# A change to a kernel

A Trainium2 kernel in raw Bass. Each change is traced through the code before it is run; then its result is given, and at the end why.

## The inputs

From the reference program:

~~~python
kernel_name = 'mk_recurrent_d2_jaxref_r8_273d60'
~~~

The reference program's inputs, by name, type and shape:

~~~text
L0_attn_x: float32 [2, 1024, 128]
L0_attn_w_qkv: float32 [128, 3072]
L0_attn_b_qkv: float32 [3072]
L0_attn_w_out: float32 [1024, 128]
L0_attn_b_out: float32 [128]
L0_ffn_router_w: float32 [128, 16]
L0_ffn_router_bias: float32 [16]
L0_ffn_expert_gate_w: float32 [15, 128, 64]
L0_ffn_expert_up_w: float32 [15, 128, 64]
L0_ffn_expert_down_w: float32 [15, 64, 128]
L0_ffn_conv_w: float32 [64, 128, 3]
L0_ffn_shared_up_w: float32 [128, 64]
L0_ffn_shared_down_w: float32 [64, 128]
L1_attn_gamma: float32 [128]
L1_attn_w_qkv: float32 [128, 3072]
L1_attn_w_out: float32 [1024, 128]
L1_ffn_w1_w: float32 [512, 128]
L1_ffn_w1_s: float32 [512]
L1_ffn_w2_w: float32 [512, 128]
L1_ffn_w2_s: float32 [512]
L1_ffn_h1_w: float32 [512, 512]
L1_ffn_h1_s: float32 [512]
L1_ffn_h2_w: float32 [512, 512]
L1_ffn_h2_s: float32 [512]
L1_ffn_w3_w: float32 [128, 512]
L1_ffn_w3_s: float32 [128]
~~~

## The kernel

This version passes the check below. Parts that the changes do not touch are left out, as marked.

~~~python
import math
from contextlib import ExitStack
import concourse.bass as bass
from concourse import mybir
F32 = mybir.dt.float32
F32R = mybir.dt.float32r
ACT = mybir.ActivationFunctionType
ALU = mybir.AluOpType
AX_X = mybir.AxisListType.X
P = 128
SEQS, LEN = 2, 1024
TOKENS = SEQS * LEN
CH = 512
CHUNKS = TOKENS // CH
HALVES = LEN // CH
HEADS, HD = 16, 64
PAIRS = HEADS // 2
STEPS = SEQS * PAIRS
KT = LEN // P
TT = CH // P
# ... lines 21 to 23 left out
HID = 512
HT = HID // P
# ... lines 26 to 34 left out
KB = 1024
W_QK = 2 * P
# ... lines 37 to 40 left out
    def sb(self, name, shape, dt=F32):
        return self.ctx.enter_context(self.nc.sbuf_tensor(self.tag + name, shape, dt))
# ... lines 43 to 51 left out
        self.nc, self.at, self.tag = nc, -(-start // 32) * 32, tag
    def sb(self, name, shape, dt=F32):
        t = self.nc.alloc_sbuf_tensor_at(self.tag + name, shape, dt, offset=self.at)
        self.at += -(-4 * math.prod(shape[1:]) // 32) * 32
        return t
# ... lines 57 to 60 left out
def load_queries(act, a, w, s_bq):
    for s in range(SEQS):
        rows = slice(HD * s, HD * s + HD)
        for odd in range(2):
            of = slice(HD * odd, HD * odd + HD)
# ... lines 66 to 74 left out
def first_norm(nc, c, a, x, xn, eps, weights_t, moe_raw, moe_w, sel_raw, sel, w, room, at, banks,
# ... lines 76 to 100 left out
        at.sem(n) for n in ("s_ident", "s_cols", "s_wq", "s_wo0", "s_mask0", "s_bq", "s_bk", "s_bv", "s_pos", "s_l", "s_raw"))
# ... lines 102 to 105 left out
        at.sem(n) for n in ("s_logits", "s_lg", "s_whi0", "s_parts", "s_route", "s_rex", "s_turn", "s_wt", "s_pad"))
    ORDER = [half + seq * HALVES for half in range(HALVES) for seq in range(SEQS)]
    E = slice(0, EXPERTS)
    SPLIT = (1, 3, 5, 7, 9, 11, 13, 14)
    PARTS = len(SPLIT)
# ... lines 111 to 119 left out
    TILES = (slice(0, 1), slice(1, TT))
    bank = [banks[:, n, :] for n in (6, 7)]
# ... lines 122 to 126 left out
    def sync(sp):
        tokens = a["x"].rearrange("k (s n) -> k s n", s=SEQS)
# ... lines 129 to 195 left out
    def tensor(pe, i):
        if i not in MEAN and i != VAR and i not in SPREAD and i != LOGITS and i not in TURNED:
            return
        if i == 0:
            pe.wait_ge(s_cur, 1)
        elif i == 1:
            bank_free(pe, 0)
        else:
            pe.wait_ge(s_oc, 2 * (i - 2) + 1)
        if i in MEAN:
            tensor_mean(pe, MEAN[i], bank[0])
        elif i == VAR:
            for p in (2, 3):
                tensor_var(pe, p, bank[0][:, p % 2 * TT:p % 2 * TT + TT])
        elif i in SPREAD:
            pe.wait_ge(s_rs, 3)
            tensor_spread(pe, SPREAD[i], bank[0])
        elif i == LOGITS:
            pe.wait_ge(s_l, 32)
            pe.wait_ge(s_cur, CHUNKS)
            for t in range(ALL):
                first = HALO + t % TT * P
                mm = pe.matmul(bank[0][:, t * EXPERTS:(t + 1) * EXPERTS], xn[:, t // TT, first:first + P], rw[:, :],
                               start=True, stop=True)
            mm.then_inc(s_logits, 1)
        else:
            pe.wait_ge(s_route, ROUTE["lo"])
            k = TURNED[i]
            for t in range(TT):
                mm = pe.transpose(bank[0][:, tile(t)], cm[:, k * TT + t, :], c.ident[:, :])
            mm.then_inc(s_turn, 1)
    def bank_free(pe, i):
        if i in MEAN:
            pe.wait_ge(s_cen, MEAN[i] + 1)
        elif i == VAR:
            pe.wait_ge(s_sd, 3)
        elif i in SPREAD:
            pe.wait_ge(s_cur, SPREAD[i] + 1)
        elif i == LOGITS:
            pe.wait_ge(s_lg, 1)
        elif i in TURNED:
            pe.wait_ge(s_wt, TURNED[i] + 1)
# ... lines 238 to 249 left out
    def scalar(act, i):
# ... lines 251 to 259 left out
        elif i in TURNED:
            k = TURNED[i]
            act.wait_ge(s_turn, k + 1)
            act.activation(weights_t[:, k, :], bank[0], ACT.Copy).then_inc(s_wt, 1)
    def vector_centre(dve, p):
        dve.wait_ge(s_mean, p + 1)
        dve.wait_ge(s_cur, 2)
        dve.tensor_tensor(centred[:, p % 2, :], x[:, ORDER[p], :], bank[0], ALU.subtract).then_inc(s_cen, 1)
    def vector_norm(dve, p):
        dve.wait_ge(s_spread, p + 1)
        dve.tensor_tensor(xn[:, ORDER[p], HALO:], centred[:, p % 2, :], bank[0], ALU.mult).then_inc(s_cur, 1)
# ... lines 271 to 278 left out
    def vector_inverse(dve, p):
        dve.wait_ge(s_sd, p + 1)
        dve.reciprocal(inverse[:, :, TILES[p]], norm[:, :, TILES[p]]).then_inc(s_rs, 1)
# ... lines 282 to 285 left out
    def vector_end(dve, i):
# ... lines 287 to 293 left out
        elif i == LOGITS:
            dve.wait_ge(s_logits, 1)
            dve.tensor_tensor(lg[:, :, :], bank[0][:, 0:ALL * EXPERTS].rearrange("r (k t n) -> r k (t n)", k=CHUNKS, n=EXPERTS),
                              rb[:, :, :].rearrange("p t n -> p (t n)").unsqueeze(1).to_broadcast([P, CHUNKS, TT * EXPERTS]),
                              ALU.add).then_inc(s_lg, 1)
    def vector(dve, i):
# ... lines 300 to 304 left out
        elif i == LOGITS + 2:
# ... lines 306 to 311 left out
            dve.tensor_tensor(pr[:, :, E], ex[:, :, :], wide(rsm), ALU.mult).then_inc(s_route, 1)
# ... lines 313 to 325 left out
        elif i == LOGITS + 4:
            dve.reduce_sum(two[:, :], m8[:, :, 0:2], AX_X).then_inc(s_route, 1)
            dve.wait_ge(s_route, ROUTE["two"])
            dve.tensor_scalar(two_eps[:, :], two[:, :], 1e-6, None, ALU.add).then_inc(s_route, 1)
# ... lines 330 to 333 left out
            dve.tensor_tensor(wt[:, :, :], mask[:, :, :], pr[:, :, E], ALU.mult).then_inc(s_route, 1)
        elif i == LOGITS + 5:
            dve.wait_ge(s_route, ROUTE["wt"])
            dve.tensor_tensor(cw[:, :, :], wt[:, :, :], wide(rtwo), ALU.mult).then_inc(s_route, 1)
# ... lines 338 to 343 left out
    def gpsimd_begin(pool):
        pool.memset(c.mean[:, :], 1.0 / P)
        pool.memset(eps[:, :], LN_EPS).then_inc(s_fill, 1)
# ... lines 347 to 370 left out
    s.sync, s.bank_free = sync, bank_free
# ... lines 372 to 377 left out
    s.s_cols, s.s_parts, s.PARTS = s_cols, s_parts, PARTS
    return s
def head_attention(nc, c, xn, w, f, room, at, banks, s_oc):
    s = Const()
    BLK = 128
    BLOCKS = LEN // BLK
    GROUPS, G = 8, 8
    TURN = GROUPS * G
# ... lines 386 to 410 left out
    s_score, s_mul, s_red, s_vt, s_vtc, s_wide, s_o = (
        at.sem(n) for n in ("s_score", "s_mul", "s_red", "s_vt", "s_vtc", "s_wide", "s_o"))
    s_top, s_sub, s_ex, s_sum, s_rec, s_prob, s_pt, s_ptc, s_y, s_yc = (
        at.sem(n) for n in ("s_top", "s_sub", "s_ex", "s_sum", "s_rec", "s_prob", "s_pt", "s_ptc", "s_y", "s_yc"))
# ... lines 415 to 424 left out
    def tensor_project(pe, b, u):
        n = b * UNITS + u
        if u == 0 and b in (0, 1, TT):
            pe.wait_ge(f.s_cur, {0: 1, 1: 2, TT: CHUNKS}[b])
# ... lines 429 to 452 left out
    def tensor_scores(pe, i, half):
# ... lines 454 to 459 left out
        if half == 1 and i >= 1:
            pe.wait_ge(s_mul, 2 * i)
            if i >= 2:
                pe.wait_ge(s_ptc, i - 1)
        for g in range(GROUPS // 2):
            of = i % 2 * GROUPS + half * GROUPS // 2 + g
# ... lines 466 to 469 left out
    def tensor_values(pe, i, half):
        if half == 0:
            if i % 2 == 0:
                pe.wait_ge(s_vo, (i // 2 + 1) * QU)
            pe.wait_ge(s_mul, 2 * i + 1)
# ... lines 475 to 477 left out
    def tensor_turn(pe, n):
        pe.wait_ge(s_prob, n + 1)
        pe.wait_ge(s_mul, 2 * min(n + 2, TURNS))
# ... lines 481 to 517 left out
    def tensor(pe, i):
        tensor_scores(pe, i, 0)
        tensor_scores(pe, i, 1)
        for b, u in units(i, (0, 1)):
            tensor_project(pe, b, u)
        for quarter in range(4):
            if i >= 2:
                tensor_out(pe, i - 2, quarter // 2, quarter % 2)
            for b, u in units(i, (2 + quarter,)):
                tensor_project(pe, b, u)
        tensor_values(pe, i, 0)
        tensor_values(pe, i, 1)
        if i >= 1:
            tensor_turn(pe, i - 1)
        f.tensor(pe, i)
        if i >= 2:
            tensor_y(pe, i - 2)
# ... lines 535 to 555 left out
    def vector_same(dve, i, half):
        dve.wait_ge(s_score, 2 * i + half + 1)
        dve.tensor_tensor(sm[half][:, :, :, :], s_ps[half][:, :, :].rearrange("r s (g h t) -> r (s g) h t", g=GROUPS // 2, t=G),
                          same[:, :, :].unsqueeze(1).to_broadcast([P, SEQS * GROUPS // 2, HEADS, G]), ALU.mult)\
           .then_inc(s_mul, 1)
    def vector_reduce(dve, i, half):
        dve.wait_ge(s_mul, 2 * i + half + 1)
        if i >= 2:
            dve.wait_ge(s_sub, i - 1)
        of = slice(half * GROUPS // 2, half * GROUPS // 2 + GROUPS // 2)
# ... lines 566 to 581 left out
    def vector(dve, i):
        n = i - 1
        vector_same(dve, i, 0)
        vector_same(dve, i, 1)
        for b, u in units(i, (0, 1)):
            vector_project(dve, b, u)
        if 0 <= n:
            dve.wait_ge(s_ex, n + 1)
            dve.reduce_sum(total[n % 2][:, :, :], by_group(ex[n % 2]), AX_X).then_inc(s_sum, 1)
            dve.wait_ge(s_sum, n + 1)
            dve.reciprocal(rtotal[n % 2][:, :, :], total[n % 2][:, :, :]).then_inc(s_rec, 1)
        for b, u in units(i, (2, 3, 4) if i % 2 else ()):
            vector_project(dve, b, u)
        vector_reduce(dve, i, 0)
        for b, u in units(i, (5,) if i % 2 else ()):
            vector_project(dve, b, u)
        vector_reduce(dve, i, 1)
        dve.wait_ge(s_red, 2 * i + 2)
        dve.reduce_max(top[i % 2][:, :, :], by_group(sc[i % 2]), AX_X).then_inc(s_top, 1)
        f.vector(dve, i)
        for b, u in units(i, () if i % 2 else (4, 5)):
            vector_project(dve, b, u)
        f.vector_end(dve, i)
    def vector_last(dve):
        n = TURNS - 1
        dve.wait_ge(s_top, n + 1)
        dve.tensor_tensor(ex[n % 2][:, :, :, :], sc[n % 2][:, :, :, :], over_heads(top[n % 2]), ALU.subtract)\
           .then_inc(s_sub, 1)
        dve.wait_ge(s_ex, n + 1)
        dve.reduce_sum(total[n % 2][:, :, :], by_group(ex[n % 2]), AX_X).then_inc(s_sum, 1)
        dve.wait_ge(s_sum, n + 1)
        dve.reciprocal(rtotal[n % 2][:, :, :], total[n % 2][:, :, :]).then_inc(s_rec, 1)
        dve.wait_ge(s_rec, n + 1)
        dve.wait_ge(s_pt, n - 1)
        dve.tensor_tensor(prob[n % 2][:, :, :, :], ex[n % 2][:, :, :, :], over_heads(rtotal[n % 2]), ALU.mult)\
           .then_inc(s_prob, 1)
# ... lines 618 to 641 left out
    def scalar_exp(act, n):
        act.wait_ge(s_sub, n + 1)
        act.activation(ex[n % 2][:, :, :, :], ex[n % 2][:, :, :, :], ACT.Exp, scale=SCALE).then_inc(s_ex, 1)
# ... lines 645 to 649 left out
    def scalar_y(act, n):
        act.wait_ge(s_y, n + 1)
        tokens = c.y[:, :].rearrange("r (s b o g t) -> r s b o g t", s=SEQS, t=G, g=GROUPS, o=BLK // TURN)
# ... lines 653 to 675 left out
    def gpsimd_keys(pool, b, j):
# ... lines 677 to 681 left out
        pool.tensor_tensor(kb[:, heads, :], w.pos[:, b * BLK:b * BLK + BLK].unsqueeze(1).to_broadcast([P, UNIT, BLK]),
                           w.bk[:, heads].unsqueeze(2).to_broadcast([P, UNIT, BLK]), ALU.add).then_inc(s_kb, 1)
# ... lines 684 to 718 left out
    s.vector_begin, s.vector, s.vector_last = vector_begin, vector, vector_last
# ... lines 720 to 725 left out
def experts(nc, c, f, head, x, xn, xr, xr_hi, xr_lo, eps, weights_t, moe_w, sel, at, only, keep):
    s = Const()
    banks = at.banks(*((n, [P, CH]) for n in ("g_ps0", "u_ps0", "g_ps1", "u_ps1", "w_ps0", "w_ps1", "y_ps", "n_ps")))
    g_ps, u_ps, w_ps = ([banks[i][:, :] for i in of] for of in ((0, 2), (1, 3), (4, 5)))
    y_ps, n_ps = (t[:, :] for t in banks[6:])
    x_hi, x_lo = ([only.sb(f"xm_{part}{i}", [P, HALO + CH], F32R) for i in range(2)] for part in ("hi", "lo"))
    sg, su = ([only.sb(f"{n}{i}", [P, CH]) for i in range(2)] for n in ("sg", "su"))
# ... lines 733 to 739 stand in the diff
    s_g, s_u, s_w, s_sg, s_su, s_h, s_hhi, s_hlo, s_y = (
        at.sem(n) for n in ("s_g", "s_u", "s_w", "s_sg", "s_su", "s_h", "s_hhi", "s_hlo", "s_y"))
    s_xhi, s_xlo, s_w8, s_own, s_sum, s_gate, s_gated, s_new = (
        at.sem(n) for n in ("s_xhi", "s_xlo", "s_w8", "s_own", "s_sum", "s_gate", "s_gated", "s_new"))
    s_mean, s_cen, s_sq, s_var, s_sd, s_rs, s_spread, s_xn = (
        at.sem(n) for n in ("s_mean", "s_cen", "s_sq", "s_var", "s_sd", "s_rs", "s_spread", "s_xn"))
    s_rsq, s_rvar, s_rsd, s_rclip, s_rrs, s_rspread, s_xr, s_xrhi, s_xrlo = (
        at.sem(n) for n in ("s_rsq", "s_rvar", "s_rsd", "s_rclip", "s_rrs", "s_rspread", "s_xr", "s_xrhi", "s_xrlo"))
    s_gcol = at.sem("s_gcol")
    ALL = CHUNKS * EPAIRS
    LAST = CHUNKS - 1
    NORMS = ("sum", "gate", "gated", "new", "mean", "cen", "sq", "var", "sd", "rs", "spread", "xn",
             "rsq", "rvar", "rsd", "rclip", "rrs", "rspread", "xr", "xr_hi", "xr_lo")
    NORMS_AT = ((), (0, 3), (3, 4), (4, 7), (7, 10), (10, 13), (13, 17), (17, 21))
    def norms(n):
        if n < EPAIRS or n >= ALL:
            return 0, ()
        return n // EPAIRS - 1, NORMS[slice(*NORMS_AT[n % EPAIRS])] if n % EPAIRS else ()
    def gates(kn):
        return (n_ps, n_ps) if kn < LAST else (gate[:, :], new[:, :])
# ... lines 760 to 792 left out
    def scalar_norm(act, kn, name):
        if name == "gate":
# ... lines 795 to 799 left out
            act.activation(gates(kn)[0], res[:, :], ACT.Silu).then_inc(s_gate, 1)
# ... lines 801 to 803 left out
        elif name == "sd":
            act.wait_ge(s_var, kn + 1)
            act.activation(norm[:, :], n_ps[:, 0:TT], ACT.Sqrt, bias=eps[:, :]).then_inc(s_sd, 1)
# ... lines 807 to 815 left out
    def vector_norm(dve, kn, name):
        if name == "sum":
            dve.wait_ge(s_y, (kn + 1) * EPAIRS)
            dve.wait_ge(s_own, kn + 1)
            dve.tensor_tensor(res[:, :], own[:, :], y_ps, ALU.add).then_inc(s_sum, 1)
        elif name == "gated":
            dve.wait_ge(s_gate, kn + 1)
            dve.scalar_tensor_tensor(out=gates(kn)[1], in0=c.y[:, kn * CH:kn * CH + CH], scalar=c.cols[:, 0:1],
                                     in1=gates(kn)[0], op0=ALU.add, op1=ALU.mult).then_inc(s_gated, 1)
        elif name == "new":
            dve.wait_ge(s_gated, kn + 1)
            dve.tensor_tensor(x[:, kn, :], x[:, kn, :], gates(kn)[1], ALU.add).then_inc(s_new, 1)
# ... lines 828 to 833 left out
        elif name == "xn":
            dve.wait_ge(s_spread, kn + 1)
            dve.tensor_tensor(xn[:, kn, now], centred[:, :], n_ps, ALU.mult).then_inc(s_xn, 1)
# ... lines 837 to 842 left out
        elif name == "xr":
            dve.wait_ge(s_gcol, 1)
            dve.wait_ge(s_rspread, kn + 1)
            dve.scalar_tensor_tensor(out=xr[:, kn, :], in0=xn[:, kn, now], scalar=gcol[:, :], in1=n_ps,
                                     op0=ALU.mult, op1=ALU.mult).then_inc(s_xr, 1)
# ... lines 848 to 851 left out
    def tensor_gates(pe, n):
        def product(to, w, e, k, cut, first, last):
            hi, lo = hi_lo(w, e)
            pe.matmul(to, hi, x_hi[k % 2][:, cut], start=first, stop=False)
            pe.matmul(to, lo, x_hi[k % 2][:, cut], start=False, stop=False)
            return pe.matmul(to, hi, x_lo[k % 2][:, cut], start=False, stop=last)
# ... lines 858 to 860 left out
        if n == 0:
            pe.wait_ge(f.s_parts, f.PARTS)
# ... lines 863 to 866 left out
        mm = product(g_ps[n % 2], "wg", e, k, now, True, e < EPAIRS - 1)
# ... lines 868 to 873 left out
        product(u_ps[n % 2], "wu", e, k, now, True, True).then_inc(s_u, 1)
# ... lines 875 to 883 left out
    def tensor(pe, n):
        k, e = n // EPAIRS, n % EPAIRS
        after_y = e == 0 and k
        if n < ALL:
            tensor_gates(pe, n)
            if not after_y:
                tensor_weights(pe, n)
        t = n - 2
        if 0 <= t < ALL:
            k_y, e_y = t // EPAIRS, t % EPAIRS
            if t == 0:
                pe.wait_ge(head.s_oc, 2 * head.TURNS - 1)
            if e_y == 0 and k_y:
                pe.wait_ge(s_sum, k_y)
            pe.wait_ge(s_hlo, t + 1)
            hi, lo = hi_lo("wd", e_y)
            r = t % RING
            pe.matmul(y_ps, hi, h_hi[r][:, :], start=e_y == 0, stop=False)
            pe.matmul(y_ps, lo, h_hi[r][:, :], start=False, stop=False)
            pe.matmul(y_ps, hi, h_lo[r][:, :], start=False, stop=e_y == EPAIRS - 1).then_inc(s_y, 1)
        if n < ALL and after_y:
            tensor_weights(pe, n)
        kn, names = norms(n)
        for name in names:
            tensor_norm(pe, kn, name)
        if n < ALL and e == EPAIRS - 1:
            pe.wait_ge(s_h, n)
            pe.matmul(w_ps[0], sel[:, EPAIRS * P:], weights_t[:, k, :], start=True, stop=True).then_inc(s_w8, 1)
    def scalar_x(act):
        act.activation(x_hi[0][:, :], xn[:, 0, :], ACT.Copy).then_inc(s_xhi, 1)
    def scalar(act, n):
        k, e = n // EPAIRS, n % EPAIRS
        if n < ALL:
# ... lines 917 to 919 left out
            act.activation(sg[n % 2][:, :], g_ps[n % 2], ACT.Silu).then_inc(s_sg, 1)
# ... lines 921 to 934 left out
    def vector_x(dve):
        dve.wait_ge(s_xhi, 1)
        dve.tensor_tensor(x_lo[0][:, :], xn[:, 0, :], x_hi[0][:, :].bitcast(F32), ALU.subtract).then_inc(s_xlo, 1)
    def vector(dve, n):
        k, e = n // EPAIRS, n % EPAIRS
        if n == 0:
            dve.wait_ge(f.s_cols, 16)
            dve.tensor_scalar(gcol[:, :], c.cols[:, 1:2], 1.0, float(P) ** 0.5, ALU.add, ALU.mult).then_inc(s_gcol, 1)
        dve.wait_ge(s_u, n + 1)
        dve.wait_ge(s_sg, n + 1)
        dve.tensor_tensor(su[n % 2][:, :], sg[n % 2][:, :], u_ps[n % 2], ALU.mult).then_inc(s_su, 1)
        if n >= RING:
            dve.wait_ge(s_hlo, n - RING + 1)
        dve.wait_ge(s_w, n + 1)
        dve.wait_ge(s_su, n + 1)
        dve.tensor_tensor(h[n % RING][:, :], su[n % 2][:, :], w_ps[n % 2], ALU.mult).then_inc(s_h, 1)
        if e == EPAIRS - 1:
            if k:
                dve.wait_ge(s_sum, k)
            dve.wait_ge(s_w8, k + 1)
            dve.tensor_tensor(own[:, :], xn[:, k, now], w_ps[0], ALU.mult).then_inc(s_own, 1)
        kn, names = norms(n)
        for name in names:
            vector_norm(dve, kn, name)
    def gpsimd(pool, n):
# ... lines 960 to 967 left out
        if e == 2 and k + 1 < CHUNKS:
            pool.wait_ge(s_xhi, k + 2)
            pool.tensor_tensor(x_lo[(k + 1) % 2][:, :], xn[:, k + 1, :], x_hi[(k + 1) % 2][:, :].bitcast(F32),
                               ALU.subtract).then_inc(s_xlo, 1)
    s.ALL = ALL
# ... lines 973 to 979 stand in the diff
def second_attention(nc, c, head, e, a, xr, xr_hi, xr_lo, early, pairs, late, at):
    s = Const()
    w_raw = early.sb("w_raw", [P, PAIRS, W_V])
# ... lines 983 to 988 left out
    w_hi, w_lo = (pairs.sb(n, [P, PAIRS, W_QK], F32R) for n in ("w_hi", "w_lo"))
# ... lines 990 to 1005 left out
        at.sem(n) for n in ("s_fill", "s_rowfill", "s_w1", "s_wo", "s_whi1", "s_wlo"))
# ... lines 1007 to 1009 left out
    s_v, s_den, s_osum, s_rcp, s_on, s_out = (
        at.sem(n) for n in ("s_v", "s_den", "s_osum", "s_rcp", "s_on", "s_out"))
    s_qhi, s_lo, s_khi, s_kall, s_d = (at.sem(n) for n in ("s_qhi", "s_lo", "s_khi", "s_kall", "s_d"))
# ... lines 1013 to 1093 left out
    def bank_free(pe, turn):
        if turn == 0:
            pe.wait_ge(e.s_xr, LAST)
            return
        unit_out(pe, *pj_uses[turn - 1])
    def unit_out(pe, q, u):
        if u[0] == "max":
            pe.wait_ge(s_mxr, all_out[q, u[1]])
        elif u[0] == "qk":
            _, t, half = u
            pe.wait_ge(s_d if t else s_lo, 2 * q + half + 1)
# ... lines 1105 to 1110 left out
        elif u[0] == "out":
            pe.wait_ge(s_out, 2 * q + u[1] + 1)
        elif u[1] == "var":
            pe.wait_ge(e.s_sd, CHUNKS)
        elif u[1] == "spread":
            pe.wait_ge(e.s_xn, CHUNKS)
        elif u[1] == "rvar":
            pe.wait_ge(e.s_rsd, CHUNKS)
        else:
            pe.wait_ge(e.s_xr, CHUNKS)
# ... lines 1121 to 1174 left out
    def tensor_maxima(pe, q, n):
# ... lines 1176 to 1180 left out
        if q == 0 and n < 3:
            if n == 0:
                pe.wait_ge(e.s_h, e.ALL)
                pe.wait_ge(e.s_own, CHUNKS)
            elif n == 2:
                pe.wait_ge(s_lo, 1)
# ... lines 1187 to 1228 left out
    def tensor_outputs(pe, m, slot):
# ... lines 1230 to 1232 left out
        if j == 0:
            if m or half:
                pe.wait_ge(s_osum, 2 * m + half)
            else:
                pe.wait_ge(e.s_cen, CHUNKS)
# ... lines 1238 to 1260 left out
    def tensor(pe, m, b):
        first, second = maximum(m, b, 0), maximum(m, b, 1)
        begin = (m, b) == (0, 0)
        if first and not begin:
            tensor_maxima(pe, *first)
        if m < STEPS:
            if begin:
                pe.wait_ge(s_fill, 2)
            tensor_scores(pe, m, 2 * b)
            tensor_scores(pe, m, 2 * b + 1)
        if begin:
            tensor_maxima(pe, *first)
        elif second:
            tensor_maxima(pe, *second)
        if before(m, b):
            tensor_unit(pe, *before(m, b))
        if begin:
            tensor_maxima(pe, *second)
        last = 16 * m + 2 * b - 2
        if 0 <= last < 16 * STEPS:
            tensor_outputs(pe, last // 16, last % 16)
            tensor_outputs(pe, last // 16, last % 16 + 1)
        if after(m, b):
            tensor_unit(pe, *after(m, b))
        for q, u in norm_at(m, b):
            if u[1] != "mean":
                bank_free(pe, turn_of[q, u])
            e.tensor_norm(pe, LAST, u[1])
    def scalar_split(act, p):
        act.wait_ge(s_w, 16 * PAIRS)
        act.activation(w_hi[:, p, :], w_raw[:, p, 0:W_QK], ACT.Copy).then_inc(s_whi, 1)
# ... lines 1292 to 1345 left out
    def scalar(act, m, b):
        if m < STEPS:
            for slot in (2 * b, 2 * b + 1):
# ... lines 1349 to 1354 left out
                act.activation(prob[:, n % RING, :, :], st_ps[:, slot % 2, :, :], ACT.Exp, scale=SCALE).then_inc(s_exp, 1)
# ... lines 1356 to 1378 left out
    def vector_split(dve, p):
        dve.wait_ge(s_whi, p + 1)
        dve.tensor_tensor(w_lo[:, p, :], w_raw[:, p, 0:W_QK], w_hi[:, p, :].bitcast(F32), ALU.subtract).then_inc(s_wlo, 1)
    def vector_low(dve, q, u):
        _, t, half = u
        whole = unit_bank(q, u)
        if t == 0:
            dve.wait_ge(s_qhi, 2 * q + half + 1)
            dve.tensor_tensor(q_lo[q % 2][:, half_of(half)], whole, q_hi[q % 2][:, half_of(half)].bitcast(F32),
                              ALU.subtract).then_inc(s_lo, 1)
# ... lines 1389 to 1395 left out
    def vector_spread_max(dve, q, u):
        half = u[1]
        dve.wait_ge(s_pj, count_of[q, u])
        dve.tensor_tensor(q_max[:, half_of(half)].rearrange("p (i n) -> p i n", i=TT),
                          unit_bank(q, u)[:, 0:P].unsqueeze(1).to_broadcast([P, TT, P]),
                          diag[:, half_of(half)].rearrange("p (i n) -> p i n", i=TT), ALU.mult).then_inc(s_max, 1)
    def vector_add_out(dve, q, u):
        half = u[1]
        if q % PAIRS:
            dve.wait_ge(s_out, 2 * (q - 1) + half + 1)
        dve.wait_ge(s_pj, count_of[q, u])
        y = c.y[:, q // PAIRS * LEN + half * CH:q // PAIRS * LEN + half * CH + CH]
        if q % PAIRS:
            dve.tensor_tensor(y, pj_ps[:, :], y, ALU.add).then_inc(s_out, 1)
        else:
            dve.tensor_copy(y, pj_ps[:, :]).then_inc(s_out, 1)
# ... lines 1412 to 1434 left out
    def vector_normalize(dve, q, half):
# ... lines 1436 to 1439 left out
        dve.tensor_tensor(o_n[:, half, :], o_sum[:, half, :], rden[:, half, :], ALU.mult).then_inc(s_on, 1)
# ... lines 1441 to 1458 left out
    def vector(dve, m, b):
        first, second = maximum(m, b, 0), maximum(m, b, 1)
        if first:
            vector_maxima(dve, *first)
        was = (m, b - 1) if b else (m - 1, BATCHES - 1)
        if after(*was) and AFTER[was[1]][0] == "out":
            vector_add_out(dve, *after(*was))
        vector_invert(dve, m, b)
        for name in NORMS_AT.get((m, b), ()):
            e.vector_norm(dve, LAST, name)
        at_b = before(m, b)
        if second:
            vector_maxima(dve, *second)
        if at_b and at_b[1][0] == "tr":
            vector_spread_max(dve, *at_b)
        if at_b and at_b[1][0] == "qk":
            vector_low(dve, *at_b)
        if b == 1 and m >= 1:
            vector_normalize(dve, m - 1, 0)
        if b == 5 and m >= 1:
            vector_normalize(dve, m - 1, 1)
# ... lines 1480 to 1487 left out
    def gpsimd(pool, m, slot):
# ... lines 1489 to 1502 left out
        pool.tensor_tensor(total, old, new, ALU.add).then_inc(s_acc, 1)
# ... lines 1504 to 1507 left out
    s.scalar_split, s.vector_split = scalar_split, vector_split
    s.s_pj, s.s_st, s.s_exp, s.s_mxr, s.s_pv, s.s_acc = s_pj, s_st, s_exp, s_mxr, s_pv, s_acc
    s.s_osum, s.s_out = s_osum, s_out
# ... lines 1511 to 1513 left out
def last_network(nc, c, e, t2, a, x, xn, out, raw, at, token_places, weight_place, pair_place, raw_place, late_place):
    s = Const()
    w_hi = {"h1": [token_places[i // 2][0].sb(f"h1_hi{i}", [P, HID], F32R) for i in range(HT)],
            "h2": [token_places[i // 2][1].sb(f"h2_hi{i}", [P, HID], F32R) for i in range(HT)],
            "m1": [token_places[2][0].sb("m1_hi0", [P, HID], F32R)], "m2": [token_places[2][0].sb("m2_hi0", [P, HID], F32R)],
            "m3": [token_places[2][1].sb(f"m3_hi{i}", [P, P], F32R) for i in range(HT)]}
    w_lo = {n: weight_place.sb(n + "_lo", list(t.shape), F32R) for n, t in raw.items()}
# ... lines 1521 to 1523 left out
    act_hi, act_lo = ([[place.sb(f"act{i}{m}{part}", [P, CH], F32R) for m in range(HT)]
                       for i, place in enumerate((first, late_place, late_place))]
# ... lines 1526 to 1531 stand in the diff
    s_full = [at.sem(f"s_full{i}") for i in range(BANKS)]
    s_sg, s_t, s_a, s_hi, s_hi_a, s_lo = (at.sem(n) for n in ("s_sgm", "s_t", "s_a", "s_him", "s_hi_a", "s_lom"))
    s_xhi, s_xlo, s_last, s_gate, s_mul, s_fin, s_store = (
        at.sem(n) for n in ("s_xhim", "s_xlom", "s_last", "s_gatem", "s_mul", "s_fin", "s_store"))
    tiles = [(n, t) for n in ("m1", "m2", "h1", "h2", "m3") for t in range(raw[n].shape[1])]
    cut_by = {n: max(i for i, (of, _) in enumerate(tiles) if of == n) + 1 for n in raw}
    EARLY = cut_by["h1"]
    USES = 2 * HT + 2 * HT
    WHOLES = 3 * HT
    def use(k, layer, m, second=0):
        n = k * USES + (2 * m + second if layer == 0 else 2 * HT + (layer - 1) * HT + m)
        return n % BANKS, n // BANKS
# ... lines 1544 to 1548 left out
    def whole_no(k, layer, m):
        return k * WHOLES + layer * HT + m
    def col(n, m):
        return c.cols[:, 2 + n * HT + m:3 + n * HT + m]
    def sync_raw(sp):
        sp.wait_ge(e.s_xrlo, CHUNKS)
        for n, t in raw.items():
# ... lines 1556 to 1564 stand in the diff
        return pe.matmul(to[:, :], w_hi[n][t][:, cut], lo[:, :], start=False, stop=last)
    def bank_free(pe, b, n):
        if n == 0:
            if b < 4:
                pe.wait_ge(t2.s_exp, 16 * STEPS)
            elif b < 6:
                pe.wait_ge(t2.s_mxr, t2.MXR_END)
            else:
                pe.wait_ge(t2.s_osum, 2 * STEPS)
            return
        k, layer, m, second = used((n - 1) * BANKS + b)
        if layer:
            pe.wait_ge(s_a, k * 2 * HT + (layer - 1) * HT + m + 1)
        elif second:
            pe.wait_ge(s_t, k * HT + m + 1)
# ... lines 1580 to 1589 stand in the diff
        for second, w in ((0, "m1"), (1, "m2")):
            b, n = use(k, 0, m, second)
            if k == 0 and m == 0:
                split(pe, w)
            bank_free(pe, b, n)
            product(pe, bank[b], w, 0, tile(m), x_hi, x_lo, True, True).then_inc(s_full[b], 1)
    def tensor_hidden(pe, k, layer, m):
        w = ("h1", "h2")[layer - 1]
        b, n = use(k, layer, m)
        bank_free(pe, b, n)
        for j in range(HT):
            if k == 0 and m == 0 and j == 0:
                split(pe, w)
            if m == 0:
# ... lines 1604 to 1620 stand in the diff
            act.wait_ge(s_raw, 16 * len(raw))
            act.wait_ge(t2.s_pj, t2.V_HALF)
        if i == EARLY:
            act.wait_ge(t2.s_pj, t2.V_END)
        act.activation(w_hi[n][t][:, :], raw[n][:, t, :], ACT.Copy).then_inc(s_hi_w, 1)
    def gpsimd_split(pool, i):
        n, t = tiles[i]
        pool.wait_ge(s_hi_w, i + 1)
        pool.tensor_tensor(w_lo[n][:, t, :], raw[n][:, t, :], w_hi[n][t][:, :].bitcast(F32), ALU.subtract).then_inc(s_lo_w, 1)
    def vector_split(dve, i):
# ... lines 1631 to 1636 stand in the diff
            act.wait_ge(s_full[b], n + 1)
        act.wait_ge(s_t, k * HT + m + 1)
        act.activation(act_hi[0][m][:, :], whole[whole_no(k, 0, m) % RING][:, :], ACT.Copy).then_inc(s_hi, 1)
    def scalar_first(act, k, m):
        b, n = use(k, 0, m)
# ... lines 1642 to 1644 left out
        act.activation(sg[m % 2][:, :], bank[b][:, :], ACT.Silu, scale=col(0, m)).then_inc(s_sg, 1)
# ... lines 1646 to 1649 left out
    def scalar_hidden(act, k, layer, m):
        b, n = use(k, layer, m)
        w_no = whole_no(k, layer, m)
        act.wait_ge(s_lo, w_no - RING + 1)
# ... lines 1654 to 1663 stand in the diff
            dve.wait_ge(t2.s_st, 16 * (STEPS - 1))
        else:
            b, n = use(k - 1, 0, HT - 1, 1)
            dve.wait_ge(s_full[b], n + 1)
        dve.tensor_copy(x_hi[:, :], xn[:, k, HALO:]).then_inc(s_xhi, 1)
        dve.wait_ge(s_xhi, k + 1)
        dve.tensor_tensor(x_lo[:, :], xn[:, k, HALO:], x_hi[:, :].bitcast(F32), ALU.subtract).then_inc(s_xlo, 1)
    def vector_cut(dve, k, m):
        dve.wait_ge(s_hi, k * HT + m + 1)
        dve.tensor_tensor(act_lo[0][m][:, :], whole[whole_no(k, 0, m) % RING][:, :], act_hi[0][m][:, :].bitcast(F32),
                          ALU.subtract).then_inc(s_lo, 1)
    def vector_first(dve, k, m):
        b, n = use(k, 0, m, 1)
        w_no = whole_no(k, 0, m)
        if w_no >= RING:
            dve.wait_ge(s_lo, w_no - RING + 1)
# ... lines 1680 to 1683 left out
        dve.scalar_tensor_tensor(out=whole[w_no % RING][:, :], in0=bank[b][:, :], scalar=col(1, m), in1=sg[m % 2][:, :],
                                 op0=ALU.mult, op1=ALU.mult).then_inc(s_t, 1)
# ... lines 1686 to 1689 left out
    def vector_hidden(dve, k, layer, m):
        w_no = whole_no(k, layer, m)
        if m == 0 and layer == 1:
            if k:
                b, n = use(k - 1, 2, HT - 1)
# ... lines 1695 to 1698 left out
        if k and m == 0 and layer == 2:
            dve.wait_ge(s_last, k)
        dve.wait_ge(s_a, k * 2 * HT + (layer - 1) * HT + m + 1)
        hi = act_hi[layer][m]
        dve.tensor_copy(hi[:, :], whole[w_no % RING][:, :]).then_inc(s_hi_a, 1)
        dve.wait_ge(s_hi_a, k * 2 * HT + (layer - 1) * HT + m + 1)
# ... lines 1705 to 1723 stand in the diff
    with ExitStack() as ctx:
        at = Place(nc, ctx)
        c = Const()
        c.ident = at.sb("ident", [P, P])
        c.ones = at.sb("ones", [P, P])
        c.mean = at.sb("mean", [P, P])
        c.y = at.sb("y", [P, TOKENS])
        c.cols = at.sb("cols", [P, 2 + 4 * HT + 1 + 1])
# ... lines 1732 to 1737 stand in the diff
        room = Region(nc, XR)
        w = Const()
        w.wq, w.wkv = room.sb("head_wq", [P, HEADS, HD]), room.sb("head_wkv", [P, HEADS, P])
        FIRST = nc.sbuf_base
        room = Region(nc, FIRST)
        weights_t = room.sb("weights_t", [CW, CHUNKS, CH], F32R)
# ... lines 1744 to 1751 left out
        HEAD = room.at
# ... lines 1753 to 1755 left out
        first = first_norm(nc, c, a, x, xn, eps, weights_t, moe_raw, moe_w, sel_raw, sel, w, room, at,
# ... lines 1757 to 1759 left out
        only = Region(nc, HEAD)
        keep = Region(nc, HEAD + 41 * KB)
# ... lines 1762 to 1765 left out
        t2 = second_attention(nc, c, head, e, a, xr, xr_hi, xr_lo, early, pairs, late, at)
        behind = Region(nc, late.at)
        raw = {n: behind.sb(f"{n}_w", [P, of, size]) for n, (of, size) in MLP_W.items()}
        WEIGHTS = late.at
        token_places = [[Region(nc, XR + 8 * KB * i + 4 * KB * half) for half in range(2)] for i in range(3)]
        end = last_network(nc, c, e, t2, a, x, xn, out, raw, at, token_places, Region(nc, WEIGHTS), Region(nc, HEAD + 56 * KB),
# ... lines 1772 to 1774 left out
        SPLIT = 8
        END = STEPS - 1
        SPLIT_END = 4
        def splits_at(m, b):
            if m == END:
                return [end.EARLY + 2 * b, end.EARLY + 2 * b + 1] if b < SPLIT_END else []
            return [m - PAIRS] if b == 4 and 0 <= m - PAIRS < end.EARLY else []
        with nc.Block() as block:
# ... lines 1783 to 1789 left out
            def _(pe):
# ... lines 1791 to 1808 left out
                for m in range(STEPS):
                    for b in range(BATCHES):
                        t2.tensor(pe, m, b)
# ... lines 1812 to 1819 stand in the diff
                end.tensor_hidden(pe, 0, 1, 3)
                end.tensor_hidden(pe, 0, 2, 0)
# ... lines 1822 to 1830 stand in the diff
                                end.tensor_hidden(pe, k, layer, m)
                end.tensor_last(pe, CHUNKS - 1)
            @block.scalar
            def _(act):
# ... lines 1835 to 1854 left out
                t2.scalar_begin(act)
                for m in range(STEPS):
                    for b in range(BATCHES):
# ... lines 1858 to 1877 stand in the diff
                first.vector_begin(dve)
                head.vector_begin(dve)
                for i in range(TURNS - 1):
                    head.vector(dve, i)
                e.vector_x(dve)
                head.vector(dve, TURNS - 1)
                head.vector_last(dve)
                for n in range(e.ALL):
# ... lines 1886 to 1888 left out
                    if SPLIT <= n < SPLIT + PAIRS:
                        t2.vector_split(dve, n - SPLIT)
                t2.vector_begin(dve)
# ... lines 1892 to 1906 stand in the diff
                t2.vector(dve, STEPS, 3)
                end.vector_hidden(dve, 0, 1, 1)
                t2.vector(dve, STEPS, 4)
                end.vector_hidden(dve, 0, 1, 2)
                t2.vector(dve, STEPS, 5)
                end.vector_hidden(dve, 0, 1, 3)
                end.vector_hidden(dve, 0, 2, 0)
# ... lines 1914 to 1922 stand in the diff
                        for m in range(HT):
                            if (k, layer) != (0, 1) and (k, layer, m) != (0, 2, 0):
                                end.vector_hidden(dve, k, layer, m)
                end.vector_last(dve, CHUNKS - 1)
            @block.gpsimd
            def _(pool):
# ... lines 1929 to 1940 left out
                for m in range(STEPS):
                    for slot in range(16):
                        t2.gpsimd(pool, m, slot)
# ... lines 1944 to 1949 stand in the diff
    from concourse.bass_utils import run_bass_kernel_spmd
    i = {k: np.asarray(v) for k, v in inputs.items()}
    f = np.float32
# ... lines 1953 to 2003 left out
    tokens = np.arange(P) // HEADS
# ... lines 2005 to 2015 left out
~~~

## The check

Each version is built for the chip and then run in the instruction-level simulator with its race detector on. The run must end, and the outputs must be finite and agree with the reference within bounds. A version can fail by a data race, a semaphore race, a deadlock, NaN or inf, wrong values, a read of memory that it has not written, or a refusal by the build. The simulator fills memory that was never written with NaN and refuses most reads of bytes that still belong to an earlier tile. The race detector takes semaphore waits and drains, with what follows from them, as order. Queue order serves between TensorE's matmuls and transposes, except in the row-tile case below; on another engine it does not order a compute instruction's write after an earlier compute instruction's read, whatever the distance. It also counts as data races, when nothing orders them, two engines on one PSUM bank and 32-partition quadrant, reads included; two matmuls from different row tiles of one tiling mode into one bank and quadrant; and two Pool instructions in which different Q7 cores both read or both write the same 16 partitions, the cores being counted from each operand's start partition. A wait on an engine's compute instruction covers its earlier compute instructions. Most reads of SBUF or PSUM bytes last written under another tensor's name are refused, padding included.

## Change 1, to the kernel above

~~~diff
--- before.py
+++ after.py
@@ -733,7 +733,7 @@
     RING = 4
     h = [only.sb(f"h{i}", [P, CH]) for i in range(RING)]
     h_hi, h_lo = ([only.sb(f"h{i}{part}", [P, CH], F32R) for i in range(RING)] for part in ("hi", "lo"))
-    gcol, idle = keep.sb("gcol", [P, 1]), keep.sb("idle", [P, 1])
+    gcol, idle = keep.sb("gcol", [P, 1]), c.idle
     own, gate, res, new = (keep.sb(n, [P, CH]) for n in ("own", "gate", "res", "new"))
     centred, squares, rsquares = (keep.sb(n, [P, CH]) for n in ("n1cen", "n1sq", "r1sq"))
     norm, inverse, rnorm, rclip, rinverse = (keep.sb(n, [P, TT]) for n in ("n1norm", "n1inv", "r1norm", "r1clip", "r1inv"))
@@ -973,7 +973,7 @@
     s.tensor, s.scalar, s.vector, s.gpsimd = tensor, scalar, vector, gpsimd
     s.tensor_gates, s.tensor_weights, s.scalar_x, s.vector_x = tensor_gates, tensor_weights, scalar_x, vector_x
     s.tensor_norm, s.scalar_norm, s.vector_norm = tensor_norm, scalar_norm, vector_norm
-    s.scalar_root_table = scalar_root_table
+    s.scalar_root_table, s.eps = scalar_root_table, eps
     s.s_y, s.s_sum, s.s_own, s.s_h, s.s_sg, s.s_su = s_y, s_sum, s_own, s_h, s_sg, s_su
     s.s_cen, s.s_sd, s.s_xn, s.s_rsd, s.s_xr, s.s_xrlo = s_cen, s_sd, s_xn, s_rsd, s_xr, s_xrlo
     return s
@@ -1526,6 +1526,7 @@
                       for part, first in (("hi", pair_place), ("lo", raw_place)))
     sg = [raw_place.sb(f"sgm{i}", [P, CH]) for i in range(2)]
     gate, res, fin = (late_place.sb(n, [P, CH]) for n in ("gate_m", "res_m", "fin"))
+    idle = c.idle
     BANKS = 7
     bank = at.banks(*((f"bank{i}", [P, CH]) for i in range(BANKS + 1)))
     s_raw, s_hi_w, s_lo_w, s_lo_v = at.sem("s_raw2"), at.sem("s_hi_w"), at.sem("s_lo_w"), at.sem("s_lo_v")
@@ -1556,9 +1557,10 @@
             sp.dma_start(t[:, :, :], a[n].rearrange("k (t n) -> k t n", t=t.shape[1])).then_inc(s_raw, 16)
     def sync_out(sp):
         for k in range(CHUNKS):
-            sp.wait_ge(s_fin, k + 1)
-            sp.dma_start(out[:, k * CH:k * CH + CH], fin[:, :]).then_inc(s_store, 16)
-        sp.wait_ge(s_store, 16 * CHUNKS)
+            for i, of in enumerate(PARTS[k]):
+                sp.wait_ge(s_fin, part_no[k, i])
+                sp.dma_start(out[:, k * CH + of.start:k * CH + of.stop], fin[:, of]).then_inc(s_store, 16)
+        sp.wait_ge(s_store, 16 * part_no[CHUNKS - 1, 1])
     def product(pe, to, n, t, cut, hi, lo, first, last):
         pe.matmul(to[:, :], w_hi[n][t][:, cut], hi[:, :], start=first, stop=False)
         pe.matmul(to[:, :], w_lo[n][:, t, cut], hi[:, :], start=False, stop=False)
@@ -1580,10 +1582,10 @@
         else:
             pe.wait_ge(s_sg, k * HT + m + 1)
     def split(pe, w):
-        if cut_by[w] <= EARLY:
-            pe.wait_ge(s_lo_w, cut_by[w])
+        if w == "h2":
+            pe.wait_ge(s_lo_v, HT)
         else:
-            pe.wait_ge(s_lo_v, cut_by[w] - EARLY)
+            pe.wait_ge(s_lo_w, cut_by[w] - (HT if w == "m3" else 0))
     def tensor_first(pe, k, m):
         if m == 0:
             pe.wait_ge(s_xlo, k + 1)
@@ -1604,17 +1606,21 @@
                 pe.wait_ge(s_lo, whole_no(k, layer - 1, j) + 1)
             mm = product(pe, bank[b], w, j, tile(m), act_hi[layer - 1][j], act_lo[layer - 1][j], j == 0, j == HT - 1)
         mm.then_inc(s_full[b], 1)
+    PARTS = [[slice(0, CH)]] * (CHUNKS - 1) + [[slice(0, CH // 2), slice(CH // 2, CH)]]
+    part_no = {(k, i): sum(len(p) for p in PARTS[:k]) + i + 1 for k in range(CHUNKS) for i in range(len(PARTS[k]))}
     def tensor_last(pe, k):
-        for j in range(HT):
-            if j == 0:
-                if k == 0:
-                    split(pe, "m3")
-                    pe.wait_ge(t2.s_out, 2 * STEPS)
-                else:
-                    pe.wait_ge(s_gate, k)
-            pe.wait_ge(s_lo, whole_no(k, 2, j) + 1)
-            mm = product(pe, bank[BANKS], "m3", j, slice(0, P), act_hi[2][j], act_lo[2][j], j == 0, j == HT - 1)
-        mm.then_inc(s_last, 1)
+        if k == 0:
+            split(pe, "m3")
+            pe.wait_ge(t2.s_out, 2 * STEPS)
+        else:
+            pe.wait_ge(s_gate, part_no[k - 1, 0])
+        for of in PARTS[k]:
+            for j in range(HT):
+                pe.wait_ge(s_lo, whole_no(k, 2, j) + 1)
+                pe.matmul(bank[BANKS][:, of], w_hi["m3"][j][:, :], act_hi[2][j][:, of], start=j == 0, stop=False)
+                pe.matmul(bank[BANKS][:, of], w_lo["m3"][:, j, :], act_hi[2][j][:, of], start=False, stop=False)
+                mm = pe.matmul(bank[BANKS][:, of], w_hi["m3"][j][:, :], act_lo[2][j][:, of], start=False, stop=j == HT - 1)
+            mm.then_inc(s_last, 1)
     def scalar_split(act, i):
         n, t = tiles[i]
         if i == 0:
@@ -1631,6 +1637,8 @@
         n, t = tiles[i]
         dve.wait_ge(s_hi_w, i + 1)
         dve.tensor_tensor(w_lo[n][:, t, :], raw[n][:, t, :], w_hi[n][t][:, :].bitcast(F32), ALU.subtract).then_inc(s_lo_v, 1)
+    def scalar_table(act, function):
+        act.activation(idle[:, :], e.eps[:, :], function)
     def scalar_cut(act, k, m):
         if k and m == 0:
             b, n = use(k - 1, 1, HT - 1)
@@ -1654,10 +1662,11 @@
         act.wait_ge(s_full[b], n + 1)
         act.activation(whole[w_no % RING][:, :], bank[b][:, :], ACT.Gelu, scale=col(1 + layer, m)).then_inc(s_a, 1)
     def scalar_last(act, k):
-        if k:
-            act.wait_ge(s_mul, k)
-        act.wait_ge(s_last, k + 1)
-        act.activation(gate[:, :], bank[BANKS][:, :], ACT.Silu, scale=col(4, 0)).then_inc(s_gate, 1)
+        for i, of in enumerate(PARTS[k]):
+            if k:
+                act.wait_ge(s_mul, part_no[k - 1, 0])
+            act.wait_ge(s_last, part_no[k, i])
+            act.activation(gate[:, of], bank[BANKS][:, of], ACT.Silu, scale=col(4, 0)).then_inc(s_gate, 1)
     def vector_x(dve, k):
         if k == 0:
             dve.wait_ge(t2.s_pj, t2.V_END)
@@ -1705,19 +1714,20 @@
         dve.tensor_tensor(act_lo[layer][m][:, :], whole[w_no % RING][:, :], hi[:, :].bitcast(F32), ALU.subtract)\
            .then_inc(s_lo, 1)
     def vector_last(dve, k):
-        if k:
-            dve.wait_ge(s_fin, k)
-        dve.wait_ge(s_gate, k + 1)
-        dve.tensor_tensor(res[:, :], c.y[:, k * CH:k * CH + CH], gate[:, :], ALU.mult).then_inc(s_mul, 1)
-        if k:
-            dve.wait_ge(s_store, 16 * k)
-        dve.wait_ge(s_mul, k + 1)
-        dve.tensor_tensor(fin[:, :], x[:, k, :], res[:, :], ALU.add).then_inc(s_fin, 1)
+        for i, of in enumerate(PARTS[k]):
+            tokens = slice(k * CH + of.start, k * CH + of.stop)
+            dve.wait_ge(s_gate, part_no[k, i])
+            dve.tensor_tensor(res[:, of], c.y[:, tokens], gate[:, of], ALU.mult).then_inc(s_mul, 1)
+            if k:
+                dve.wait_ge(s_store, 16 * k)
+            dve.wait_ge(s_mul, part_no[k, i])
+            dve.tensor_tensor(fin[:, of], x[:, k, of], res[:, of], ALU.add).then_inc(s_fin, 1)
     s.TILES, s.EARLY = len(tiles), EARLY
     s.sync_raw, s.sync_out = sync_raw, sync_out
     s.tensor_first, s.tensor_hidden, s.tensor_last = tensor_first, tensor_hidden, tensor_last
     s.vector_split, s.gpsimd_split, s.scalar_split, s.scalar_first, s.scalar_hidden, s.scalar_last = (
         vector_split, gpsimd_split, scalar_split, scalar_first, scalar_hidden, scalar_last)
+    s.scalar_table = scalar_table
     s.vector_x, s.vector_first, s.vector_hidden, s.vector_last = vector_x, vector_first, vector_hidden, vector_last
     return s
 def two_layers(nc, a, out):
@@ -1732,6 +1742,7 @@
         x = at.sb("x", [P, CHUNKS, CH])
         xn = at.sb("xn", [P, CHUNKS, HALO + CH])
         eps = at.sb("eps", [P, 1])
+        c.idle = at.sb("idle", [P, 1])
         XR = nc.sbuf_base
         xr = at.sb("xr", [P, CHUNKS, CH])
         xr_hi, xr_lo = (at.sb(n, [P, CHUNKS, CH], F32R) for n in ("xr_hi", "xr_lo"))
@@ -1812,8 +1823,8 @@
                 t2.tensor(pe, STEPS, 0)
                 for m in range(HT):
                     end.tensor_first(pe, 0, m)
+                t2.tensor(pe, STEPS, 1)
                 end.tensor_hidden(pe, 0, 1, 0)
-                t2.tensor(pe, STEPS, 1)
                 end.tensor_hidden(pe, 0, 1, 1)
                 t2.tensor(pe, STEPS, 3)
                 end.tensor_hidden(pe, 0, 1, 2)
@@ -1822,9 +1833,9 @@
                 t2.tensor(pe, STEPS, 7)
                 for k in range(CHUNKS):
                     if k:
-                        end.tensor_last(pe, k - 1)
                         for m in range(HT):
                             end.tensor_first(pe, k, m)
+                        end.tensor_last(pe, k - 1)
                     for layer in (1, 2):
                         for m in range(HT):
                             if (k, layer) != (0, 1) and (k, layer, m) != (0, 2, 0):
@@ -1858,20 +1869,22 @@
                         t2.scalar(act, m, b)
                         for i in splits_at(m, b):
                             end.scalar_split(act, i)
+                end.scalar_table(act, ACT.Silu)
                 t2.scalar(act, STEPS, 0)
                 for m in range(HT):
                     end.scalar_first(act, 0, m)
-                end.scalar_hidden(act, 0, 1, 0)
+                end.scalar_table(act, ACT.Gelu)
                 t2.scalar(act, STEPS, 1)
                 for k in range(CHUNKS):
                     if k:
-                        end.scalar_last(act, k - 1)
                         for m in range(HT):
                             end.scalar_first(act, k, m)
+                        end.scalar_last(act, k - 1)
+                        end.scalar_table(act, ACT.Gelu)
                     for layer in (1, 2):
                         for m in range(HT):
-                            if (k, layer, m) != (0, 1, 0):
-                                end.scalar_hidden(act, k, layer, m)
+                            end.scalar_hidden(act, k, layer, m)
+                    end.scalar_table(act, ACT.Silu)
                 end.scalar_last(act, CHUNKS - 1)
             @block.vector
             def _(dve):
@@ -1892,15 +1905,14 @@
                 for m in range(STEPS):
                     for b in range(BATCHES):
                         t2.vector(dve, m, b)
-                        if m == END:
-                            for i in splits_at(m, b):
-                                end.vector_split(dve, i)
-                            if b == SPLIT_END:
-                                end.vector_x(dve, 0)
+                        if m == END and b == SPLIT_END:
+                            end.vector_x(dve, 0)
+                        if m == END and b >= SPLIT_END:
+                            end.vector_split(dve, end.EARLY + b - SPLIT_END)
                 t2.vector(dve, STEPS, 0)
-                t2.vector(dve, STEPS, 1)
                 for m in range(HT):
                     end.vector_first(dve, 0, m)
+                t2.vector(dve, STEPS, 1)
                 end.vector_x(dve, 1)
                 end.vector_hidden(dve, 0, 1, 0)
                 t2.vector(dve, STEPS, 2)
@@ -1914,9 +1926,9 @@
                 t2.vector(dve, STEPS + 1, 0)
                 for k in range(CHUNKS):
                     if k:
-                        end.vector_last(dve, k - 1)
                         for m in range(HT):
                             end.vector_first(dve, k, m)
+                        end.vector_last(dve, k - 1)
                     if k and k + 1 < CHUNKS:
                         end.vector_x(dve, k + 1)
                     for layer in (1, 2):
@@ -1944,6 +1956,8 @@
                         if m < END and slot % 2:
                             for i in splits_at(m, slot // 2):
                                 end.gpsimd_split(pool, i)
+                for i in range(end.TILES - HT, end.TILES):
+                    end.gpsimd_split(pool, i)
 def kernel(**inputs):
     import numpy as np
     import concourse.bacc as bacc
~~~

### Trace

1. Hunks in order.
- 733: `idle` becomes `c.idle`; `keep` loses one 32-byte entry.
- 973: exports `eps`.
- 1526: `idle = c.idle` in `last_network`.
- 1556: `sync_out` stores per part; `s_fin`, `s_store`, `fin`.
- 1580: `split` waits on `s_lo_v` for h2, on `s_lo_w` otherwise.
- 1604: `PARTS`, `part_no`; `tensor_last` per part into `bank[7]`; `s_last`, `s_gate`.
- 1631: `scalar_table` writes `idle` from `eps`, no wait, no increment.
- 1654: `scalar_last` per part; reads `bank[7]`, writes `gate`.
- 1705: `vector_last` per part; the wait on `s_fin` is removed; `res`, `fin`.
- 1732: `idle` allocated before `XR`.
- 1812, 1822: TensorE order.
- 1858: ScalarE order, table calls.
- 1892, 1914: VectorE order and splits.
- 1944: Pool splits the last HT tiles.

2. Counts. CHUNKS = 4, HT = 4. `part_no`: (0,0)=1, (1,0)=2, (2,0)=3, (3,0)=4, (3,1)=5. Each of `s_last`, `s_gate`, `s_mul`, `s_fin` reaches 5. `s_store` ends at 80 = `16 * part_no[3, 1]`. The totals agree.

3. Weight splits. Tiles: m1 0, m2 1, h1 2–5, h2 6–9, m3 10–13; EARLY = 6, TILES = 14. ScalarE splits 6..13 at m = 15, b = 0..3. VectorE now splits `EARLY + b - 4`. `last = 16 * m + 2 * b - 2` implies 8 batches, so b = 4..7 gives tiles 6..9 and `s_lo_v` reaches 4 = HT. Pool does 0..5, then 10..13; `s_lo_w` reaches 10 = 14 − 4, the m3 wait. h1 waits for 6. `s_lo_w` is incremented by Pool alone and `s_lo_v` by VectorE alone. Pool operands are SBUF starting at partition 0. Whether `w_lo["m3"]` overlies bytes that are still live is decided by lines left out; each split follows `s_hi_w`, which the tile's copy raises.

4. Layout. `XR` and `FIRST` move up by a small amount; `keep` shrinks by 32 bytes; all regions are relative. No sum is needed.

5. `idle`. Only ScalarE writes it in the printed lines and nothing printed reads it. The check names write-after-read on one queue as unordered, and these are writes after writes. Between table calls ScalarE waits on semaphores such as `s_full`, which follow TensorE's waits on `s_a`/`s_sg` of later ScalarE instructions, covering earlier ones for most pairs. `eps` is written by `pool.memset(eps...)` under the same name; ScalarE's own wait is left out. No certain fault is shown.

6. `bank[7]` for k ≤ 3, first part. TensorE `tensor_last(k)` waits `s_gate >= part_no[k-1, 0]` = k, so ScalarE's read for chunk k−1 is complete. For k = 3 the value 3 is chunk 2's read. Closed.

7. `bank[7]` for k = 3, second part. Is part 1's write ordered against part 0's read? TensorE: part 0 writes columns 0:256, `mm.then_inc(s_last, 1)` gives 4. The loop goes on to part 1, columns 256:512. Its only wait is `pe.wait_ge(s_lo, whole_no(3, 2, j) + 1)`, values 45..48, already met in part 0. ScalarE: `act.wait_ge(s_last, part_no[3, 0])` = 4, then `act.activation(gate[:, of], bank[BANKS][:, of], ...)` reads columns 0:256. `bank[7]` is `[P, CH]` fp32, 2 KiB per partition, one bank, and both accesses cover all 128 partitions. The `s_gate` wait stands before the part loop and asks for 3 only. `s_lo` = 48 comes from `vector_hidden(3, 2, 3)`, which precedes all of this. So the twelve matmuls of part 1 and ScalarE's read of part 0 have no order in either direction. The Trainium skill, page "PSUM — Partial Sum Buffer", states that two engines on one bank and quadrant collide even at disjoint columns. The check counts this pair as a data race, and no schedule supplies the missing edge.

8. Accumulation bits. Part 1's `start=j == 0` clears the bits of the whole bank, but part 0's group has finished in TensorE order and its data stay. The values are unaffected.

9. Removed `dve.wait_ge(s_fin, k)`. `res` is read by the `fin` add of chunk k−1 and written by the multiply of chunk k, both on VectorE. Is there another chain? Between them `vector_hidden` issues `tensor_copy(...).then_inc(s_hi_a, 1)` followed by `dve.wait_ge(s_hi_a, ...)`; a wait on a VectorE instruction covers its earlier ones. From `vector_last(k-1)` to `vector_last(k)` lie the hidden layers of chunk k, for k = 1, 2, 3. That closes it. In chunk 3 parts 0 and 1 touch disjoint columns of `res`, `gate`, `fin`.

10. `fin` and `s_store`. For k = 3 both parts wait for 48, which are the stores of chunks 0..2. At part 1 the store of (3,0) may add to the count, but VectorE already passed 48 at part 0, before that store could be issued. Stores for k ≤ 2 are serial: `s_fin` k+1 follows `s_store >= 16k`. Stores 4 and 5 are in flight together, waited for only at 80. A detector complaint on the repeated 48 is unlikely and would come after step 7's access.

11. `gate`. ScalarE waits `s_mul >= k` before overwriting, the multiply of chunk k−1. Sound for both parts.

12. Reorder in the k loop. TensorE: first(k) ×4, last(k−1), hidden. ScalarE: first(k), last(k−1). VectorE: first(k), last(k−1), x(k+1). `tensor_first(k)` needs `s_xlo` k+1, issued in round k−1. `scalar_last(k-1)` needs `s_last` after TensorE's firsts, which need `s_sg`/`s_t` from earlier ScalarE and VectorE work. `vector_hidden` layer 2 waits `s_last >= k`, and `part_no[k-1, 0]` = k still. `s_lo` order on VectorE is unchanged. No cycle appears; the positions of `scalar_cut` and `vector_cut` are left out.

13. Reorder at the seam with `t2`. TensorE now runs `t2.tensor(STEPS, 1)` after first(0) and before hidden(0,1,0); ScalarE runs `t2.scalar(STEPS, 1)` before hidden(0,1,0); VectorE runs first(0) before `t2.vector(STEPS, 1)`. `tensor_first(0)` uses 0..7 take banks 0..6, then 0. Bank 6 (use 6, m = 3) waits `t2.s_osum >= 32`. With `last = 254` at (16, 0), the final outputs are issued before the firsts. If `s_osum` 32 came from `t2.vector(STEPS, 1)`, `vector_first(0, 3)` could still be reached only after bank 0's second use, behind bank 6 on TensorE, which would be a cycle. The producer of `s_osum` is left out, so this stays open.

14. Weighing. Step 7 is shown by printed lines and holds on every schedule. It lies at the end of the kernel. The possible cycle of step 13 and the unwaited writes to `idle` would come earlier but rest on lines left out or, for `idle`, would be the same class. The forecast is a data race: TensorE writing columns 256:512 of `bank[7]` while ScalarE reads columns 0:256 in chunk 3.

Verdict before the run: it fails with a data race (chance of passing: 4 in 100).

### Result

The version failed with a data race.

~~~text
PsumBankConflict: PSUM bank conflict (core 0): Activation READ(bank7) and the earlier PE WRITE(bank7) both use PSUM bank 7, partitions 0-31, and nothing orders them: the earlier instruction is PE instruction #6192 and engine Activation is only synchronized with PE instructions through #6180.
Prior Instruction I-8549 :  PE Matmult out=[dt.float32@bank7_set+256:[[512, 128], [1, 256]]] in=[dt.float32r@act23lo_234_set+256:[[512, 128], [1, 256]], dt.float32r@m3_hi3_200_set:[[128, 128], [1, 128]]] start_tensor_calc=False stop_tensor_calc=True tile_size=(128, 128) tile_position=(0, 0)  update:S[s_last]++1
Current Instruction I-10992 : ACT Activation wait:S[s_last]>=4 out=[dt.float32@gate_m_237_set:[[512, 128], [1, 256]]] in=[dt.float32@bank7_set:[[512, 128], [1, 256]], 0, dt.float32@cols_set+18:[[20, 128], [1, 1]], 0] func=ActivationFunctionType.Silu  update:S[s_gatem]++1
~~~

## Trying a fix

Step 7 found this fault: PE #6192 ends part 1's twelve matmuls into bank 7; Activation, having waited for `s_last` 4, is synchronized only through #6180, part 0's last. Giving part 1 free bank 1 keeps the overlap, which a wait on `s_gate` would lose.

~~~diff
--- before.py
+++ after.py
@@ -1608,4 +1608,5 @@
         mm.then_inc(s_full[b], 1)
     PARTS = [[slice(0, CH)]] * (CHUNKS - 1) + [[slice(0, CH // 2), slice(CH // 2, CH)]]
+    last_bank = (bank[BANKS], bank[CHUNKS * USES % BANKS])
     part_no = {(k, i): sum(len(p) for p in PARTS[:k]) + i + 1 for k in range(CHUNKS) for i in range(len(PARTS[k]))}
     def tensor_last(pe, k):
@@ -1615,10 +1616,11 @@
         else:
             pe.wait_ge(s_gate, part_no[k - 1, 0])
-        for of in PARTS[k]:
+        for i, of in enumerate(PARTS[k]):
+            to = last_bank[i][:, of]
             for j in range(HT):
                 pe.wait_ge(s_lo, whole_no(k, 2, j) + 1)
-                pe.matmul(bank[BANKS][:, of], w_hi["m3"][j][:, :], act_hi[2][j][:, of], start=j == 0, stop=False)
-                pe.matmul(bank[BANKS][:, of], w_lo["m3"][:, j, :], act_hi[2][j][:, of], start=False, stop=False)
-                mm = pe.matmul(bank[BANKS][:, of], w_hi["m3"][j][:, :], act_lo[2][j][:, of], start=False, stop=j == HT - 1)
+                pe.matmul(to, w_hi["m3"][j][:, :], act_hi[2][j][:, of], start=j == 0, stop=False)
+                pe.matmul(to, w_lo["m3"][:, j, :], act_hi[2][j][:, of], start=False, stop=False)
+                mm = pe.matmul(to, w_hi["m3"][j][:, :], act_lo[2][j][:, of], start=False, stop=j == HT - 1)
             mm.then_inc(s_last, 1)
     def scalar_split(act, i):
@@ -1667,5 +1669,5 @@
                 act.wait_ge(s_mul, part_no[k - 1, 0])
             act.wait_ge(s_last, part_no[k, i])
-            act.activation(gate[:, of], bank[BANKS][:, of], ACT.Silu, scale=col(4, 0)).then_inc(s_gate, 1)
+            act.activation(gate[:, of], last_bank[i][:, of], ACT.Silu, scale=col(4, 0)).then_inc(s_gate, 1)
     def vector_x(dve, k):
         if k == 0:
~~~

Bank 64 % 7 = 1 was last filled by use 57, layer 1, m = 1, whose read raises `s_a` to 26. Part 1 follows `s_lo` 45, and `vector_hidden(3, 2, 0)` raised that after `s_a` 29, so bank 1 is free. Counts and space are unchanged. The repeated wait for 48 on `s_store` is safe, since the store of part 0 is ordered after the counted ones. A fault in the remaining stores is the small risk. Chance of passing: 93 in 100.

The patched version passed the check.

The run confirms that part 1 in bank 1 leaves nothing to collide with ScalarE's read of part 0, and that no other fault stops the patched version, which was not run on a chip. The patch cures the fault: no wait is added, and the split of chunk 3 and its overlap stay. The existing `s_lo` waits guard the reuse of bank 1. The printed lines show no other place to mend.

## Why change 1 failed

The rule is in the check and in the Trainium skill, "PSUM — Partial Sum Buffer": two engines on one bank and quadrant need an order, even at disjoint columns. Before the change, each chunk raised `s_last` once, after all its matmuls, and `pe.wait_ge(s_gate, k)` held the next chunk.

A chip would be harmed where the two accesses overlap in time: that page reports `PSUM_COLLISION` with status 1004 and mostly wrong data for the colliding reader.

The trace in hindsight. Step 7 decided it, and it holds.

Step 3 is wrong that left-out lines decide whether `w_lo["m3"]` overlies live bytes: `weight_place` and `behind` both start at `late.at` and hold the same shapes in the same order, so each `w_lo` tile lies on its own `raw` tile, and the copy that reads that tile raises `s_hi_w` before the split. Step 4 gives no ground for "No sum is needed": the regions move up in SBUF, and the build shows that they still fit. Step 12 names the wrong semaphores for TensorE's firsts: by `use` and `bank_free`, seven of the eight products of `tensor_first` for a chunk k ≥ 1 wait for `s_a` of chunk k−1, the eighth waits for `s_sg` of chunk k, and none waits for `s_t`.

Steps 5, 12 and 13 rested partly on left-out lines; step 3 inferred 8 batches. The patched version differs only in the bank of part 1, so it keeps everything those steps doubted. Its pass settles that step 13's cycle through `t2.s_osum` does not arise, and that the check accepts the unwaited `idle` writes (step 5), the removed `s_fin` wait (step 9) and the repeated `s_store` wait of 48 (step 10). That last wait is safe because the store of chunk 3's part 0 is issued after `s_fin` 4, so its increment is ordered after those that the wait counted.

To carry over. When a matmul output is split into column parts so that a reader can start on the first part early, check whether the parts lie in one PSUM bank and quadrant. If they do, the later part needs another free bank or quadrant, or its matmuls and the earlier part's reader need an order, in either direction, because disjoint columns still collide.
